# A change to a kernel

A Trainium2 kernel in Tile. Each change is traced through the code before it is run; then its result is given, and at the end why.

## The inputs

From the reference program:

~~~python
kernel_name = 'mk_gnn_preln_d1_gnn_r8_42dbf4'
_drawn_inputs = setup_inputs
def setup_inputs(seed: int=0):
    np.random.seed(seed)
    _w = jnp.asarray
    def _rec_inputs():
        import jax
        import jax.numpy as jnp
        _gk = jax.random.key(seed)
        x = -0.0003713 + 1 * jax.random.normal(jax.random.fold_in(_gk, 1), (12500, 128), jnp.float32)
        src = jax.random.randint(jax.random.fold_in(_gk, 2), (200000,), 0, 12500, jnp.int32)
        dst = jax.random.randint(jax.random.fold_in(_gk, 3), (200000,), 0, 12500, jnp.int32)
        _o = jnp.argsort(dst, stable=True)
        src = src[_o]
        dst = dst[_o]
        edge_weight = jax.random.uniform(jax.random.fold_in(_gk, 12), (200000,), jnp.float32, 0.0, 0.999999)
        return (x, src, dst, edge_weight)
    x, src, dst, edge_weight = _rec_inputs()
    def _L0_gnn_setup():
        import jax
        import jax.numpy as jnp
        import numpy as np
        N = 12500
        D = 128
        M = 200000
        TOPK = 16
        DECAY_LAMBDA = 1.0
        key = jax.random.key(seed)
        ks = jax.random.split(key, 7)
        scale = 1.0 / np.sqrt(D)
        return {'node_feats': jax.random.normal(ks[0], (N, D), jnp.float32), 'edge_index': jax.random.randint(ks[1], (2, M), 0, N, dtype=jnp.int64), 'edge_dt': jax.random.uniform(ks[2], (M,), jnp.float32), 'W_self': jax.random.normal(ks[3], (D, D), jnp.float32) * scale, 'W_msg': jax.random.normal(ks[4], (D, D), jnp.float32) * scale, 'W_Q': jax.random.normal(ks[5], (D, D), jnp.float32) * scale, 'W_K': jax.random.normal(ks[6], (D, D), jnp.float32) * scale}
    _L0_gnn_all = _L0_gnn_setup()
    _L0_gnn_in = {k: v for k, v in _L0_gnn_all.items() if k in ('W_self', 'W_msg', 'W_Q', 'W_K')}
    del _L0_gnn_all
    return {'x': x, 'src': src, 'dst': dst, 'edge_weight': edge_weight, 'L0_gnn_W_self': _L0_gnn_in['W_self'], 'L0_gnn_W_msg': _L0_gnn_in['W_msg'], 'L0_gnn_W_Q': _L0_gnn_in['W_Q'], 'L0_gnn_W_K': _L0_gnn_in['W_K']}
def setup_inputs(seed=0):
    import zlib
    import numpy as np
    out = dict(_drawn_inputs(seed))
    spreads = {}
    factors = {}
    for name, (base, spread) in spreads.items():
        noise = np.random.default_rng([zlib.crc32(name.encode()), seed]).standard_normal(out[name].shape)
        drawn = base * np.exp(spread * noise) if base else spread * noise
        out[name] = jnp.asarray(drawn.astype(out[name].dtype))
    for name, factor in factors.items():
        out[name] = (out[name] * factor).astype(out[name].dtype)
    return out
~~~

## The kernel

This version passes the check below. Parts that the changes do not touch are left out, as marked.

~~~python
import math
from contextlib import ExitStack
import concourse.bass as bass
import concourse.tile as tile
from concourse import mybir
from concourse.bass import ds
from concourse.masks import make_identity
from concourse._compat import with_exitstack
F32 = mybir.dt.float32
BF16 = mybir.dt.bfloat16
I32 = mybir.dt.int32
U32 = mybir.dt.uint32
AF = mybir.ActivationFunctionType
OP = mybir.AluOpType
AX = mybir.AxisListType
SP = mybir.EngineType.SP
PSUM = bass.MemoryType.PSUM
P = 128
TOPK = 16
EPS = 1e-5
NEG = -(2.0 ** 120)
FLOOR = -(2.0 ** 119)
GC = 14
NJ = GC + 1
KM = 40
WN = 40
HALO = 64
TAIL = 4
XT = 1024
RAW = 4
def largest_divisor(n, most):
    return max(d for d in range(1, most + 1) if n % d == 0)
PRE = 16
STEP = 8
WW = STEP * (NJ - 1) + WN
assert WW >= PRE + P
def lead(j):
    return STEP * j - PRE
def bc(ap, n):
    return ap.unsqueeze(2).to_broadcast([ap.shape[0], ap.shape[1], n])
def upper(ap):
    return ap.bitcast(BF16).rearrange("p (n two) -> p n two", two=2)[:, :, 1]
def bm(ap, n):
    return ap.unsqueeze(1).to_broadcast([ap.shape[0], n, ap.shape[1]])
# ... lines 45 to 57 left out
):
    nc = tc.nc
    N, D = x.shape
    (M,) = src.shape
    assert D == P and N >= XT and M < 1 << 24
    NT = -(-N // P)
    LAST = N - (NT - 1) * P
    CH = -(-M // P)
    G = -(-CH // GC)
    assert G > TAIL + 2
    EG = GC * P
    CPR = GC
    RW = CPR * P
    RR = -(-CH // CPR)
    RF = M // RW
    REM = M - RF * RW
    assert RR == G and RR <= P and RF > 1 and (REM == 0 or REM >= P)
    CW = GC * (G + 1)
    assert CW >= RR * CPR
    const = ctx.enter_context(tc.tile_pool(name="const", bufs=1))
    dram = ctx.enter_context(tc.tile_pool(name="dram", bufs=1, space=bass.MemoryType.DRAM))
    psum = ctx.enter_context(tc.tile_pool(name="psum", bufs=1, space=PSUM))
    h_tab = dram.tile([N + P, D], F32, name="h_tab")
    x_end = dram.tile([XT + P, D], F32, name="x_end")
    def bank(tag, bufs):
        return psum.tile([P, 512], F32, tag=tag, bufs=bufs, name=tag)
    ident = const.tile([P, P], F32, name="ident")
    ones = const.tile([P, 1], F32, name="ones")
    onerow = const.tile([1, P], F32, name="onerow")
    zrow = const.tile([1, WW], BF16, name="zrow")
    alz = [const.tile([P, NJ * (WW + STEP)], F32, name=f"alz{i}") for i in range(2)]
    sl1 = [const.tile([P, NJ, KM + 1], F32, name=f"sl1{i}") for i in range(2)]
    slots = const.tile([P, KM], F32, name="slots")
    nvec = const.tile([P, 1], F32, name="nvec")
    minus = const.tile([P, 1], F32, name="minus")
    rel = const.tile([RR, RW + P], BF16, name="rel")
    a_qk = const.tile([P, P], F32, name="a_qk")
    wselfT = const.tile([P, P], F32, name="wselfT")
    wmsgT = const.tile([P, P], F32, name="wmsgT")
    idx_all = const.tile([P, CW], I32, name="idx_all")
    dec_all = const.tile([P, CW], F32, name="dec_all")
    pd = const.tile([P, 32, G], BF16, name="pd")
    dlw = pd[:, 16:16 + NJ, :].rearrange("e j g -> e g j")
    minus_at = const.tile([32, 2, NJ, KM], BF16, name="minus_at")
    idxo = const.tile([P, TAIL], I32, name="idxo")
    row_i = const.tile([1, 2, G], I32, name="row_i")
    any_i = const.tile([1, 1], I32, name="any_i")
    uns = const.tile([1, 1], F32, name="uns")
    rows_pool = ctx.enter_context(tc.tile_pool(name="rows", bufs=1))
    chunks = [min(NJ, CH - GC * g) for g in range(G)]
    own = [min(GC, CH - GC * g) for g in range(G)]
    T = [{} for _ in range(G)]
    def gather(g, j0, j1, index, table=h_tab):
        if j0 == 0:
            T[g]["hs"] = rows_pool.tile([P, GC, D], F32, name="hs", bufs=8)
        for j in range(j0, j1):
            nc.gpsimd.indirect_dma_start(
                out=T[g]["hs"][:, j, :], out_offset=None, in_=table[0:N, :],
                in_offset=bass.IndirectOffsetOnAxis(ap=index(j), axis=0))
    PASSES = 6
    slowly = range(20, G - 2, PASSES)
    AT_A_TIME = -(-P // PASSES)
    AT_ONCE = 8
    def gather_at_once(g, table):
        gather(g, 0, own[g], lambda j: idx_all[:, GC * g + j:GC * g + j + 1], table)
    def let_go(g, k):
        j0, j1 = 2 * k, min(2 * k + 2, own[g] - (g in slowly))
        if j0 >= j1:
            return
        if k == 0:
            T[g]["ix"] = rows_pool.tile([P, GC], I32, name="ix", bufs=7)
        ix = T[g]["ix"]
        nc.vector.tensor_copy(ix[:, j0:j1], idx_all[:, GC * g + j0:GC * g + j1])
        gather(g, j0, j1, lambda j: ix[:, j:j + 1])
    def row_stats(pool, rows, n, name, between=lambda: None):
        st = pool.tile([rows.shape[0], n, 6], F32, bufs=1, name=f"st{name}")
        for t in range(n):
            if t == 3:
                between()
            nc.vector.bn_stats(st[:, t, :], rows[:, t, :])
        (m0, v0), (m1, v1) = ((st[:, :, k], st[:, :, k + 1]) for k in (1, 4))
        sm = pool.tile([rows.shape[0], n], F32, bufs=1, name=f"sm{name}")
        dm = pool.tile([rows.shape[0], n], F32, bufs=1, name=f"dm{name}")
        rs = pool.tile([rows.shape[0], n], F32, bufs=1, name=f"rs{name}")
        nc.vector.tensor_sub(dm, m0, m1)
        nc.vector.tensor_add(sm, m0, m1)
        nc.vector.scalar_tensor_tensor(dm, dm, D / 4.0, dm, op0=OP.mult, op1=OP.mult)
        nc.vector.tensor_add(rs, v0, v1)
        nc.vector.tensor_add(rs, rs, dm)
        nc.vector.tensor_scalar(rs, rs, 1.0 / D, EPS, op0=OP.mult, op1=OP.add)
        nc.scalar.sqrt(rs, rs)
        return rs, sm
    def normed(rows, n0, n1, rs, sm):
        if n0 == 0:
            nc.vector.reciprocal(rs, rs)
            nc.vector.scalar_tensor_tensor(sm, sm, -0.5, rs, op0=OP.mult, op1=OP.mult)
        for t in range(n0, n1):
            nc.scalar.activation(rows[:, t, :], rows[:, t, :], AF.Relu, bias=sm[:, t:t + 1],
                                 scale=rs[:, t:t + 1])
    def raw_stats(g):
        T[g]["raw"] = row_stats(rows_pool, T[g]["hs"], own[g], f"r{g % 2}")
    def raw_normed(g):
        normed(T[g]["hs"], 0, own[g], *T[g]["raw"])
    def raw_begun(g):
        normed(T[g]["hs"], 0, 1, *T[g]["raw"])
    def raw_finished(g, part):
        rows, (rs, sm) = T[g]["hs"], T[g]["raw"]
        if part < 3:
            normed(rows, 1 + 3 * part, 4 + 3 * part, rs, sm)
            return
        for t in range(10, own[g]):
            nc.vector.tensor_scalar(rows[:, t, :], rows[:, t, :], rs[:, t:t + 1], sm[:, t:t + 1],
                                    op0=OP.mult, op1=OP.add)
            nc.vector.tensor_scalar(rows[:, t, :], rows[:, t, :], 0.0, None, op0=OP.max)
    w0 = rows_pool.tile([P, NJ], F32, name="w0")
    zpad = rows_pool.tile([P, D], F32, name="zpad")
    later = []
    order = ctx.enter_context(ExitStack())
    order.enter_context(tc.manual_schedule())
    HP = largest_divisor(N, P)
    HT = N // HP
    sizes, left = [], HT
    for n in (5, 10, 20, 25, 25, 15):
        sizes.append(min(n, left))
        left -= sizes[-1]
    sizes = [n for n in sizes + [left] if n]
    cuts = [(a, b) for a, b in ((0, HP - HP % 16), (HP - HP % 16, HP)) if a < b]
    by_part = lambda a: a[0:N, :].rearrange("(p t) d -> p t d", t=HT)
    with tc.tile_pool(name="edges", bufs=1) as ep, ExitStack() as stage:
        prep = stage.enter_context(tc.tile_pool(name="prep", bufs=1))
        RL = HALO + RW
        src_r = ep.tile([RR, RL], I32, name="src_r")
        h0 = src_r.bitcast(F32)
        h1 = ep.tile([RR, RL], F32, name="h1")
        dst_r = ep.tile([RR, RL + P], I32, name="dst_r")
        ew_r = ep.tile([RR, RW], F32, name="ew_r")
        b_i = ep.tile([1, G], I32, name="b_i")
        bad = ep.tile([P, 4], F32, name="bad")
        row = ep.tile([1, 4, G + 1], F32, name="row")
        ws = [ep.tile([P, P], F32, name=f"w{k}_sb") for k in range(4)]
        def sixteens(a, b):
            m = b - (b - a) % 16
            return [(p, q) for p, q in ((a, m), (m, b)) if p < q]
        def load_rows(t, a):
            for p0, p1 in sixteens(0, RF):
                nc.sync.dma_start(t[p0:p1, 0:RW], a[p0 * RW:p1 * RW].rearrange("(p c) -> p c", c=RW))
            if REM:
                nc.sync.dma_start(t[RF:RF + 1, 0:REM], a[RF * RW:M].rearrange("(p c) -> p c", p=1))
                nc.sync.dma_start(t[RF:RF + 1, REM:RW], a[0:RW - REM].rearrange("(p c) -> p c", p=1))
        def to_columns(rows, lo, put):
            for j0 in range(0, CPR, 4):
                j1 = min(j0 + 4, CPR)
                pt = bank("q", 3)
                for j in range(j0, j1):
                    nc.tensor.transpose(pt[:, (j - j0) * RR:(j - j0 + 1) * RR],
                                        rows[:, lo + j * P:lo + (j + 1) * P], ident[0:RR, 0:RR])
                put(lambda t: t[:, j0:j1, :],
                    pt[:, 0:(j1 - j0) * RR].rearrange("e (j p) -> e j p", p=RR))
        load_rows(src_r, src)
        xs, t = [], 0
        for i, n in enumerate(sizes):
            xg = prep.tile([HP, n, D], F32, name=f"xg{i}")
            for a, b in cuts:
                nc.sync.dma_start(xg[a:b], by_part(x)[a:b, t:t + n, :])
            xs.append((t, n, xg))
            t += n
        for t, w in zip(ws, (w_q, w_k, w_self, w_msg)):
            nc.sync.dma_start(t, w)
        nc.sync.dma_start(b_i[:, 1:G], bass.AP(dst.tensor, dst.offset + EG - 1, [[EG, 1], [EG, G - 1]]))
        make_identity(nc, ident)
        nc.gpsimd.iota(slots, pattern=[[1, KM]], base=0, channel_multiplier=0,
                       allow_small_or_imprecise_dtypes=True)
        nc.gpsimd.iota(nvec, pattern=[[0, 1]], base=0, channel_multiplier=1,
                       allow_small_or_imprecise_dtypes=True)
        jj, eq = (alz[0][0:32, NJ * KM * k:NJ * KM * (k + 1)].rearrange("p (j k) -> p j k", k=KM) for k in range(2))
        nc.gpsimd.iota(jj, pattern=[[1, NJ], [0, KM]], base=0, channel_multiplier=0,
                       allow_small_or_imprecise_dtypes=True)
        nc.gpsimd.iota(dst_r, pattern=[[1, RL + P]], base=1 << 21, channel_multiplier=0)
        nc.gpsimd.memset(dst_r[0:1, 0:HALO], -1)
        nc.sync.dma_start(dst_r[0:1, HALO:], dst[0:RW + P].rearrange("(p c) -> p c", p=1))
        k = RF if REM else RF - 1
        for p0, p1 in sixteens(1, k):
            nc.sync.dma_start(dst_r[p0:p1, :],
                              bass.AP(dst.tensor, dst.offset + p0 * RW - HALO, [[RW, p1 - p0], [1, RL + P]]))
        nc.sync.dma_start(dst_r[k:k + 1, 0:HALO + M - k * RW], dst[k * RW - HALO:M].rearrange("(p c) -> p c", p=1))
        load_rows(ew_r, ew)
        nc.gpsimd.memset(alz[1], 0.0)
        nc.vector.memset(ones, 1.0)
        nc.vector.memset(onerow, 1.0)
        nc.vector.memset(zrow, 0.0)
# ... lines 248 to 252 left out
        for k in (15, 31):
            nc.vector.memset(pd[:, k, :], 1.0)
        nc.vector.memset(pd[:, GC:NJ, G - 1:G], 0.0)
        nc.vector.memset(dec_all[:, RR * CPR:CW], 0.0)
        nc.vector.tensor_scalar(minus, nvec, -1.0, None, op0=OP.mult)
        kk = ep.tile([32, 3], F32, name="kk")
        for w in range(2):
            nc.vector.tensor_scalar(kk[:, 0:1], nvec[0:32, :], -16.0 * w, None, op0=OP.add)
            nc.vector.tensor_scalar(kk[:, 1:2], kk[:, 0:1], 15.0, None, op0=OP.is_equal)
            nc.vector.tensor_scalar(eq, jj, kk[:, 0:1], None, op0=OP.is_equal)
            nc.vector.scalar_tensor_tensor(minus_at[:, w, :, :], bm(slots[0:32, :], NJ), kk[:, 1:2], eq,
                                           op0=OP.mult, op1=OP.subtract)
        src_f = src_r.bitcast(F32)[:, 0:RW]
        nc.vector.tensor_copy(src_f[:, 0:4 * P], src_r[:, 0:4 * P])
        nc.vector.tensor_copy(src_f[:, 4 * P:], src_r[:, 4 * P:RW])
        by_chunk = lambda t: t[:, 0:RR * CPR].rearrange("e (p j) -> e j p", j=CPR)
        to_columns(src_f, 0, lambda at, p: nc.vector.tensor_copy(at(by_chunk(idx_all)), p))
        for g in range(RAW):
            gather_at_once(g, x)
        stat = {0: row_stats(prep, xs[0][2], sizes[0], "x0")}
        def finish(i):
            t0, n, xg = xs[i]
            normed(xg, 0, n, *stat[i])
            for a, b in cuts:
                nc.sync.dma_start(by_part(h_tab)[a:b, t0:t0 + n, :], xg[a:b])
        for i in range(len(xs)):
            if i + 1 < len(xs):
                stat[i + 1] = row_stats(prep, xs[i + 1][2], sizes[i + 1], f"x{i + 1}", lambda: finish(i))
            else:
                finish(i)
        for j in range(NJ):
            nc.vector.memset(w0[:, j:j + 1], float(lead(j)))
        nc.vector.memset(alz[0], 0.0)
        for k in range(2):
            nc.vector.memset(sl1[k][:, :, KM:], 1.0)
        for g in range(2):
            raw_stats(g)
        pw = bank("s", 1)
        nc.tensor.matmul(pw[:, 0:P], lhsT=ws[0], rhs=ws[1], start=True, stop=True)
        nc.tensor.transpose(pw[:, P:2 * P], ws[2], ident)
        nc.tensor.transpose(pw[:, 2 * P:3 * P], ws[3], ident)
        nc.scalar.mul(a_qk, pw[:, 0:P], 1.0 / math.sqrt(D))
        nc.scalar.copy(wselfT, pw[:, P:2 * P])
        nc.scalar.copy(wmsgT, pw[:, 2 * P:3 * P])
        first, used, count = row[:, 0, 0:G], row[:, 1, 0:G], row[:, 2, 0:G]
        nc.vector.tensor_scalar(row[:, 0, 1:G], b_i[:, 1:G], 1.0, None, op0=OP.add)
        nc.vector.tensor_copy(used, first)
        nc.vector.tensor_sub(count, row[:, 0, 1:G + 1], first)
        nc.vector.tensor_scalar(row[:, 1, 0:G - TAIL], row[:, 0, 0:G - TAIL], float(N - P), None, op0=OP.min)
        nc.vector.tensor_copy(row_i[:, 0, :], used)
        nc.vector.tensor_scalar(row[:, 3, 0:TAIL], row[:, 0, G - TAIL:G], float(-(N - XT)), 0.0,
                                op0=OP.add, op1=OP.max)
        nc.vector.tensor_copy(row_i[:, 1, G - TAIL:G], row[:, 3, 0:TAIL])
        let_go(RAW, 0)
        pb = bank("s", 1)
        nc.tensor.matmul(pb[:, 0:G], lhsT=onerow, rhs=used, start=True, stop=True)
        nc.tensor.matmul(pb[:, G:2 * G], lhsT=onerow, rhs=count, start=True, stop=True)
        dst_f = dst_r.bitcast(F32)
        nc.vector.tensor_copy(dst_f, dst_r)
        let_go(RAW, 1)
        nc.vector.tensor_scalar(rel, dst_f[:, HALO:], dst_f[:, HALO - 1:HALO], 1.0, op0=OP.subtract, op1=OP.subtract)
        let_go(RAW, 2)
        raw_normed(0)
        nc.vector.memset(h0[:, 0:1], 0.0)
        nc.vector.tensor_tensor(h0[:, 1:RL], dst_f[:, 1:RL], dst_f[:, 0:RL - 1], op=OP.is_equal)
        let_go(RAW, 3)
        nc.vector.tensor_tensor_scan(h1, h0, h0, 0.0, op0=OP.mult, op1=OP.add)
        let_go(RAW, 4)
        raw_normed(1)
        bb = rows_pool.tile([P, 2, G], F32, name="bb")
        nc.vector.tensor_copy(bb, pb[:, 0:2 * G].rearrange("p (a g) -> p a g", a=2))
        for j0 in range(0, NJ, 4):
            j1 = min(j0 + 4, NJ)
            pt = bank("q", 3)
            for j in range(j0, j1):
                nc.tensor.matmul(pt[:, (j - j0) * RR:(j - j0 + 1) * RR], lhsT=rel[:, j * P:(j + 1) * P],
                                 rhs=upper(ident[0:RR, 0:RR]), start=True, stop=True)
            nc.vector.tensor_tensor(pd[:, 16 + j0:16 + j1, :],
                                    pt[:, 0:(j1 - j0) * RR].rearrange("e (j g) -> e j g", g=RR),
                                    bc(w0[:, j0:j1], RR), op=OP.subtract)
        to_columns(h1, HALO, lambda at, p: nc.scalar.copy(at(pd), p))
        nc.scalar.copy(pd[:, GC:NJ, 0:G - 1], pd[:, 0:1, 1:G])
        to_columns(ew_r, 0, lambda at, p: nc.scalar.activation(at(by_chunk(dec_all)), p, AF.Exp, scale=-1.0))
        let_go(RAW, 5)
        nc.vector.scalar_tensor_tensor(h0[:, HALO:RL], dst_f[:, HALO - 1:RL - 1], 0.0, dst_f[:, HALO:RL],
                                       op0=OP.add, op1=OP.is_gt, accum_out=bad[0:RR, 1:2])
        flags = ep.tile([1, 4], F32, name="flags")
        nc.vector.tensor_reduce(flags[:, 0:1], count, axis=AX.X, op=OP.max)
        nc.vector.tensor_scalar(flags[:, 0:1], flags[:, 0:1], float(P), None, op0=OP.is_gt)
        nc.vector.tensor_scalar(flags[:, 1:2], row[:, 0, G - TAIL:G - TAIL + 1], float(N - XT), None, op0=OP.is_lt)
        nc.vector.tensor_scalar(flags[:, 2:3], row[:, 0, G - TAIL - 1:G - TAIL], float(N - P), None, op0=OP.is_gt)
        nc.vector.tensor_reduce(bad[0:1, 3:4], flags[:, 0:3], axis=AX.X, op=OP.add)
        ends = rel.rearrange("g (j p) -> g j p", p=P)
        lo, hi = ends[:, :, 0], ends[:, :, P - 1]
        at_most = ep.tile([RR, 2], F32, name="at_most")
        below, out_of = (ep.tile([RR, NJ], F32, name=f"out_of{k}") for k in range(2))
        nc.vector.tensor_scalar(at_most[:, 0:1], dst_f[:, HALO - 1:HALO], -1.0, float(N - 2), op0=OP.mult, op1=OP.add)
        nc.vector.tensor_copy(at_most[:, 1:2], rel[:, EG - 1:EG])
        nc.vector.tensor_tensor(at_most[:, 0:1], at_most[:, 0:1], at_most[:, 1:2], op=OP.min)
        nc.vector.tensor_scalar(out_of, hi, at_most[:, 0:1], None, op0=OP.min)
        nc.vector.tensor_tensor(out_of, out_of, w0[0:RR, :], op=OP.subtract)
        nc.vector.tensor_scalar(out_of, out_of, WN - 0.5, None, op0=OP.is_gt)
        nc.vector.tensor_scalar(below, lo, 0.0, None, op0=OP.max)
        nc.vector.tensor_tensor(below, below, w0[0:RR, :], op=OP.subtract)
        nc.vector.scalar_tensor_tensor(out_of, below, 0.0, out_of, op0=OP.is_lt, op1=OP.max)
        nc.vector.tensor_scalar(below, lo, at_most[:, 0:1], None, op0=OP.is_le)
        nc.vector.scalar_tensor_tensor(out_of, out_of, 1.0, below, op0=OP.mult, op1=OP.mult,
                                       accum_out=bad[0:RR, 2:3])
        badc = rows_pool.tile([P, 4], F32, name="badc")
        nc.vector.tensor_copy(badc, bad)
        let_go(RAW, 6)
        t0 = ep.tile([P, TAIL], F32, name="t0")
        t1 = ep.tile([P, TAIL], F32, name="t1")
        nc.vector.tensor_scalar(t0, bb[:, 1, G - TAIL:G], nvec, float(1 << 20), op0=OP.is_le, op1=OP.mult)
        nc.vector.tensor_scalar(t1, bb[:, 0, G - TAIL:G], nvec, None, op0=OP.add)
        nc.vector.tensor_add(t1, t1, t0)
        nc.vector.tensor_copy(idxo, t1)
    def all_checked():
        pb = bank("x", 1)
        nc.tensor.matmul(pb[0:1, 0:4], lhsT=ones, rhs=badc, start=True, stop=True)
        total = rows_pool.tile([1, 1], F32, name="total")
        nc.vector.tensor_reduce(total, pb[0:1, 0:4], axis=AX.X, op=OP.add)
        nc.vector.tensor_scalar(any_i, total, 1.0, None, op0=OP.min)
        nc.vector.tensor_scalar(uns, pb[0:1, 1:2], 1.0, None, op0=OP.min)
# ... lines 377 to 381 left out
    def to_out(pool, po, hT_cols, agg, rden, x_t):
        agn = pool.tile([P, D], F32, name="agn")
        nc.scalar.activation(agn, agg, AF.Copy, scale=rden)
        nc.tensor.transpose(po[:, 0:P], agn, ident)
        aggT = pool.tile([P, P], F32, name="aggT")
        nc.scalar.copy(aggT, po[:, 0:P])
        nc.tensor.matmul(po[:, P:2 * P], lhsT=hT_cols, rhs=wselfT, start=True, stop=False)
        nc.tensor.matmul(po[:, P:2 * P], lhsT=aggT, rhs=wmsgT, start=False, stop=True)
        o = pool.tile([P, D], F32, name="o")
        nc.vector.scalar_tensor_tensor(o, po[:, P:2 * P], 0.0, x_t, op0=OP.max, op1=OP.add)
        return o
    def softmax_rest(pool, v16):
        top = pool.tile([P, 1], F32, name="top")
        nc.vector.tensor_scalar(top, v16[:, 0:1], FLOOR, None, op0=OP.max)
        nm = pool.tile([P, 1], F32, name="nm")
        nc.vector.tensor_scalar(nm, top, -1.0, None, op0=OP.mult)
        e16 = pool.tile([P, TOPK], F32, name="e16")
        den = pool.tile([P, 1], F32, name="den")
        nc.scalar.activation(e16, v16, AF.Exp, bias=nm, accum_out=den)
        rden = pool.tile([P, 1], F32, name="rden")
        nc.vector.tensor_scalar(rden, den, 0.25, None, op0=OP.max)
        nc.vector.reciprocal(rden, rden)
        return top, e16, rden
    with tc.tile_pool(name="win", bufs=2) as win:
        so = bank("s", 1)
        et = bank("e", 1)
        def rows_of(g, j):
            if j == GC - 1 and g in slowly:
                return T[g]["late"]
            return T[g]["hs"][:, j, :] if j < GC else T[g + 1]["hs"][:, 0, :]
        def start_of(g, row, most):
            return nc.values_load(row_i[0:1, row, g:g + 1], engines=[SP], min_val=0, max_val=most,
                                  skip_runtime_bounds_check_because="clamped above")
        def load_nodes(g):
            k = G - TAIL
            st = start_of(g, 0, N - P if g < k else N)
            T[g]["h_r"] = rows_pool.tile([P, D], F32, name="h_r", bufs=3)
            nc.sync.dma_start(T[g]["h_r"], h_tab[ds(st, P), :])
            T[g]["x_t"] = rows_pool.tile([P, D], F32, name="x_t", bufs=10)
            if g < k:
                nc.sync.dma_start(T[g]["x_t"], x[ds(st, P), :])
            else:
                nc.sync.dma_start(T[g]["x_t"], x_end[ds(start_of(g, 1, XT), P), :])
        def h_turned(g):
            nc.tensor.transpose(so[:, 0:P], T[g]["h_r"], ident)
        def h_turned_out(g):
            T[g]["hT"] = win.tile([P, P], F32, name="hT", bufs=8)
            nc.scalar.copy(T[g]["hT"], so[:, 0:P])
        def q_made(g):
            nc.tensor.matmul(so[:, P:2 * P], lhsT=T[g]["hT"], rhs=a_qk, start=True, stop=True)
        def q_out(g):
            T[g]["q"] = win.tile([P, D], F32, name="q", bufs=2)
            nc.scalar.copy(T[g]["q"], so[:, P:2 * P])
        def far_of(g, b):
            n0, n1 = 4 * P * b, min(4 * P * (b + 1), chunks[g] * P)
            if n0 >= n1:
                return
            if b == 0:
                T[g]["far"] = win.tile([P, NJ * P], BF16, name="far")
            pr = bank("a", 1)
            nc.tensor.matmul(pr[:, 0:n1 - n0], lhsT=upper(ident[0:RR, g:g + 1]).to_broadcast([RR, P]),
                             rhs=rel[:, n0:n1], start=True, stop=True)
            nc.scalar.activation(T[g]["far"][:, n0:n1], pr[:, 0:n1 - n0], AF.Square, bias=minus)
        def to_edges(g):
            n = chunks[g] * P
            T[g]["to_e"] = win.tile([P, NJ * P], F32, name="to_e", bufs=4)
            nc.scalar.activation(T[g]["to_e"][:, 0:n], T[g]["far"][:, 0:n], AF.Relu, bias=1.0, scale=-1.0)
        def edges_turned(g):
            pr = bank("a", 1)
            nc.tensor.matmul(pr[0:32, 0:P], lhsT=pd[:, :, g], rhs=upper(ident),
                             start=True, stop=True)
            T[g]["pdT"] = win.tile([32, P], BF16, name="pdT")
            nc.scalar.copy(T[g]["pdT"], pr[0:32, 0:P])
        def away(g, b):
            if b == 0:
                T[g]["aw"] = win.tile([P, 2 * NJ * KM], BF16, name="aw")
            n0, n1 = 400 * b, 400 * b + 400
            pr = bank("a", 1)
            nc.tensor.matmul(pr[:, 0:400], lhsT=T[g]["pdT"],
                             rhs=minus_at.rearrange("k w j s -> k (w j s)")[:, n0:n1], start=True, stop=True)
            nc.scalar.activation(T[g]["aw"][:, n0:n1], pr[:, 0:400], AF.Square)
        def places(g):
            T[g]["opo"] = win.tile([P, 2, NJ, KM], F32, name="opo", bufs=4)
            nc.scalar.activation(T[g]["opo"].rearrange("e w j s -> e (w j s)"), T[g]["aw"], AF.Relu, bias=1.0,
                                 scale=-1.0)
            T[g]["po"], T[g]["ow"] = T[g]["opo"][:, 0], T[g]["opo"][:, 1]
        def q_to_edges(g, b):
            j0, j1 = 4 * b, min(4 * b + 4, chunks[g])
            if j0 >= j1:
                return
            T[g]["pq", b] = pq = bank("q", 3)
            for j in range(j0, j1):
                nc.tensor.matmul(pq[:, (j - j0) * P:(j - j0 + 1) * P],
                                 lhsT=T[g]["to_e"][:, j * P:(j + 1) * P], rhs=T[g]["q"], start=True, stop=True)
        def scores(g, b):
            if b == 0:
                T[g]["s"] = win.tile([P, NJ], F32, name="s", bufs=4)
            for j in range(4 * b, min(4 * b + 4, chunks[g])):
                c = GC * g + j
                prod = win.tile([P, D], F32, name="prod")
                nc.vector.scalar_tensor_tensor(
                    prod, rows_of(g, j), dec_all[:, c:c + 1],
                    T[g]["pq", b][:, (j % 4) * P:(j % 4 + 1) * P],
                    op0=OP.mult, op1=OP.mult, accum_out=T[g]["s"][:, j:j + 1])
        def scores_in_slots(g):
            n = chunks[g]
            nc.vector.tensor_tensor(sl1[g % 2][:, 0:n, 0:KM], T[g]["po"][:, 0:n, :],
                                    bc(T[g]["s"][:, 0:n], KM), op=OP.mult)
        def slots_by_node(g, b):
            n = chunks[g]
            if b == 0:
                nc.tensor.matmul(et[0:KM + 1, 0:WW], lhsT=zrow[:, 0:KM + 1], rhs=zrow, start=True, stop=False)
            for j in range(5 * b, min(5 * b + 5, n)):
                nc.tensor.matmul(et[0:KM + 1, STEP * j:STEP * j + WN], lhsT=sl1[g % 2][:, j, :],
                                 rhs=T[g]["ow"][:, j, :], start=False, stop=(j == n - 1))
        def slots_out(g):
            T[g]["eT"] = win.tile([KM + 1, P], F32, name="eT")
            nc.scalar.copy(T[g]["eT"], et[0:KM + 1, PRE:PRE + P])
        def node_by_slots(g):
            nc.tensor.transpose(et[:, 256:256 + KM + 1], T[g]["eT"], ident[0:KM + 1, 0:KM + 1])
        def best(g):
            pt = et[:, 256:256 + KM + 1]
            ell = win.tile([P, KM], F32, name="ell")
            nc.vector.tensor_scalar(ell, slots, pt[:, KM:KM + 1], NEG, op0=OP.is_ge, op1=OP.mult)
            nc.vector.tensor_add(ell, ell, pt[:, 0:KM])
            T[g]["v16"] = v16 = win.tile([P, TOPK], F32, name="v16")
            rest = win.tile([P, KM], F32, name="rest")
# ... lines 509 to 512 left out
            T[g]["km"] = km = win.tile([P, KM + 3], F32, name="km")
# ... lines 514 to 517 left out
        def sum_of_exps(g):
            T[g]["e16"] = win.tile([P, TOPK], F32, name="e16")
            T[g]["den"] = win.tile([P, 1], F32, name="den")
            nc.scalar.activation(T[g]["e16"], T[g]["v16"], AF.Exp, bias=T[g]["km"][:, KM:KM + 1],
                                 accum_out=T[g]["den"])
        def one_over_sum(g):
            T[g]["rden"] = rden = win.tile([P, 1], F32, name="rden", bufs=4)
            nc.vector.tensor_scalar(rden, T[g]["den"], 0.25, None, op0=OP.max)
            nc.vector.reciprocal(rden, rden)
        def kept_to_edges(g):
            T[g]["px"] = px = psum.tile([P, NJ + 1, 64], F32, tag="x", bufs=1, name="x")
            for j in range(chunks[g]):
                nc.tensor.matmul(px[:, j, 0:KM + 3], lhsT=upper(T[g]["to_e"][:, j * P:(j + 1) * P]),
                                 rhs=upper(T[g]["km"]), start=True, stop=True)
        def on_edges(g):
            n, px = chunks[g], T[g]["px"]
            T[g]["up"] = up = win.tile([P, NJ], F32, name="up", bufs=3)
            nc.vector.tensor_reduce(up[:, 0:n], px[:, 0:n, KM:KM + 3], axis=AX.X, op=OP.add)
            nc.vector.tensor_add(up[:, 0:n], up[:, 0:n], T[g]["s"][:, 0:n])
            nc.vector.tensor_scalar(up[:, 0:n], up[:, 0:n], 0.0, None, op0=OP.min)
            mine = win.tile([P, NJ, KM], F32, name="mine", bufs=1)
            nc.vector.tensor_tensor(mine[:, 0:n, :], px[:, 0:n, 0:KM], T[g]["po"][:, 0:n, :], op=OP.mult)
            T[g]["kept"] = kept = win.tile([P, NJ], F32, name="kept", bufs=3)
            nc.vector.tensor_reduce(kept[:, 0:n], mine[:, 0:n, :], axis=AX.X, op=OP.add)
        def exps(g):
            n = chunks[g]
            nc.scalar.activation(T[g]["up"][:, 0:n], T[g]["up"][:, 0:n], AF.Exp)
        def weights(g):
            n, kept = chunks[g], T[g]["kept"]
            nc.vector.tensor_tensor(kept[:, 0:n], T[g]["up"][:, 0:n], kept[:, 0:n], op=OP.mult)
            nc.vector.tensor_tensor(alz[g % 2].rearrange("e (j w) -> e j w", w=WW + STEP)[:, 0:n, 0:WN],
                                    T[g]["ow"][:, 0:n, :], bc(kept[:, 0:n], WN), op=OP.mult)
        def sums(g, part, at=None):
            n = chunks[g]
            if part == 0:
                T[g]["pa"] = et[:, 384:384 + P] if at is None else at
            half = n // 2
            for j in range(half) if part == 0 else range(half, n):
                nc.tensor.matmul(T[g]["pa"], lhsT=alz[g % 2][:, WW * j + PRE:WW * j + PRE + P],
                                 rhs=rows_of(g, j), start=(j == 0), stop=(j == n - 1))
        def sums_out(g):
            T[g]["agn"] = win.tile([P, D], F32, name="agn")
            nc.scalar.activation(T[g]["agn"], T[g]["pa"], AF.Copy, scale=T[g]["rden"])
        def sums_turned(g):
            nc.tensor.transpose(so[:, 2 * P:3 * P], T[g]["agn"], ident)
        def sums_turned_out(g):
            T[g]["aggT"] = win.tile([P, P], F32, name="aggT")
            nc.scalar.copy(T[g]["aggT"], so[:, 2 * P:3 * P])
        def products(g):
            nc.tensor.matmul(so[:, 3 * P:4 * P], lhsT=T[g]["hT"], rhs=wselfT, start=True, stop=False)
            nc.tensor.matmul(so[:, 3 * P:4 * P], lhsT=T[g]["aggT"], rhs=wmsgT, start=False, stop=True)
        def output(g):
            T[g]["o"] = win.tile([P, D], F32, name="o")
            nc.vector.scalar_tensor_tensor(T[g]["o"], so[:, 3 * P:4 * P], 0.0, T[g]["x_t"],
                                           op0=OP.max, op1=OP.add)
        def store(g):
            if g < G - TAIL:
                nc.sync.dma_start(out[ds(start_of(g, 0, N - P), P), :], T[g]["o"])
            else:
                k = g - (G - TAIL)
                nc.gpsimd.indirect_dma_start(
                    out=out[:, :], out_offset=bass.IndirectOffsetOnAxis(ap=idxo[:, k:k + 1], axis=0),
                    in_=T[g]["o"], in_offset=None, bounds_check=N - 1, oob_is_err=False)
        def some_rows(g, part):
            c = GC * g + GC - 1
            if part == 0:
                T[g]["late"] = win.tile([P, D], F32, name="late")
                T[g]["late_i"] = win.tile([1, P], I32, name="late_i")
                nc.sync.dma_start(T[g]["late_i"], src[c * P:(c + 1) * P].rearrange("(o p) -> o p", o=1))
            last = min(AT_A_TIME * (part + 1), P)
            for e in range(AT_A_TIME * part, last, AT_ONCE):
                f = min(e + AT_ONCE, last)
                _, numbers = nc.values_load_multi_w_load_instructions(
                    T[g]["late_i"][0:1, e:f], engines=[SP], min_val=0, max_val=N - 1,
                    skip_runtime_bounds_check_because="nodes' numbers")
                for k, st in enumerate(numbers):
                    nc.sync.dma_start(T[g]["late"][e + k:e + k + 1, :], h_tab[ds(st, 1), :])
        def at(g, stage, *args):
            if 0 <= g < G:
                stage(g, *args)
        for i in range(-3, G - 1):
            at(i + 3, load_nodes)
# ... lines 600 to 602 left out
            if i == 8:
                nc.sync.dma_start(h_tab[N:N + P, :], zpad)
                nc.sync.dma_start(x_end[XT:XT + P, :], zpad)
                nc.sync.dma_start(x_end[0:XT, :], x[N - XT:N, :])
            def raw(part):
                if i in (1, 2):
                    raw_finished(i + 1, part)
            def more(k):
                if i in (-1, 0, 1):
                    g = i + 6
                else:
                    g, k = (i + 4, k + 2) if k < 5 else (i + 5, k - 5)
                    if g < 8:
                        return
                if i >= -1 and g < G:
                    let_go(g, k)
# ... lines 619 to 628 left out
            at(i + 1, far_of, 1)
            raw(0)
            for b in range(3):
                at(i - 1, slots_by_node, b)
# ... lines 633 to 637 left out
            at(i - 1, slots_out)
            raw(1)
            at(i, q_to_edges, 2)
            at(i + 1, far_of, 3)
            raw(2)
            at(i + 2, h_turned)
            at(i, scores, 0)
# ... lines 645 to 665 left out
            at(i + 1, places)
            at(i, scores, 3)
            at(i, scores_in_slots)
            if i == 0:
                raw_stats(2)
                raw_stats(3)
                raw_begun(2)
                raw_begun(3)
            if i in (1, 2):
                raw_finished(i + 1, 3)
            more(6)
            at(i + 2, q_made)
            if i > 0 and later:
                later.pop(0)()
        L = G - 1
        blocks = -(-chunks[L] // 4)
        def turned(g):
            sums_turned(g)
            sums_turned_out(g)
        def begun(g):
            sums(g, 0, bank("a", 1)[:, 0:P])
        def all_slots(g):
            for b in range(3):
                slots_by_node(g, b)
            slots_out(g)
        def kept_on_edges(g):
            one_over_sum(g)
            on_edges(g)
            exps(g)
        def written(g):
            output(g)
            store(g)
# ... lines 698 to 755 left out
    GR = 4
    GP = largest_divisor(M // GR, P)
    GE = GR * GP
    NCHUNK = M // GE
    NB = NT + 1
    assert NCHUNK * GE == M and NB <= P
    with tc.tile_pool(name="gen", bufs=1) as gen, tc.If(nc.values_load(
            any_i[0:1, 0:1], min_val=0, max_val=1,
            skip_runtime_bounds_check_because="0 or 1") > 0):
        iot = gen.tile([P, TOPK + GE], F32, name="iot")
        nc.gpsimd.iota(iot, pattern=[[1, TOPK + GE]], base=0, channel_multiplier=0,
                       allow_small_or_imprecise_dtypes=True)
        cand = gen.tile([P, TOPK + GE], F32, name="cand")
        csrc = gen.tile([P, TOPK + GE], F32, name="csrc")
        v16 = gen.tile([P, TOPK], F32, name="v16g")
        gT = gen.tile([P, P], F32, name="gTg")
        hTt = gen.tile([P, P], F32, name="hTt")
        nid_t = gen.tile([P, 1], F32, name="nid_t")
        rows_i = gen.tile([1, 3, NT], I32, name="rows_i")
        nid_g = gen.tile([P, NT], F32, name="nid_g")
# ... lines 776 to 781 left out
        pos = gen.tile([NB, 1], F32, name="pos")
        nc.vector.memset(pos, 0.0)
        bound = gen.tile([NB, 1], F32, name="bound")
# ... lines 785 to 787 left out
        while step:
            probe = gen.tile([NB, 1], I32, name="probe")
            nc.vector.tensor_scalar(probe, pos, float(step - 1), float(M - 1), op0=OP.add, op1=OP.min)
            seen = gen.tile([NB, 1], I32, name="seen")
# ... lines 792 to 794 left out
            less = gen.tile([NB, 1], F32, name="less")
            nc.vector.tensor_scalar(less, seen, bound, None, op0=OP.is_lt)
            inside = gen.tile([NB, 1], F32, name="inside")
# ... lines 798 to 802 left out
        row = gen.tile([1, 4, NT + 1], F32, name="grow")
        lo, hi, clo, chi = row[:, 0, 0:NT], row[:, 0, 1:NB], row[:, 1, 0:NT], row[:, 2, 0:NT]
# ... lines 805 to 815 left out
        def chunk(k):
            k = nc.s_assert_within(k, 0, NCHUNK - 1,
                                   skip_runtime_bounds_check_because="the loop ends at NCHUNK or before")
            e_i = gen.tile([GR, GP], I32, name="ge_i")
            nc.sync.dma_start(e_i, src[ds(k * GE, GE)].rearrange("(c p) -> c p", p=GP))
            e_w = gen.tile([GR, GP], F32, name="ge_w")
            nc.sync.dma_start(e_w, ew[ds(k * GE, GE)].rearrange("(c p) -> c p", p=GP))
            dstb = gen.tile([P, GE], I32, name="gdstb")
            nc.sync.dma_start(dstb, dst[ds(k * GE, GE)].partition_broadcast(P))
            srcb = gen.tile([P, GE], I32, name="gsrcb")
            nc.sync.dma_start(srcb, src[ds(k * GE, GE)].partition_broadcast(P))
            e_f = gen.tile([GR, GP], F32, name="ge_f")
# ... lines 828 to 831 left out
            idx = gen.tile([GP, GR], I32, name="gidx")
            nc.vector.tensor_copy(idx, pe[0:GP, 0:GR])
            dec = gen.tile([GP, GR], F32, name="gdec")
            nc.scalar.activation(dec, pe[0:GP, 64:64 + GR], AF.Exp, scale=-1.0)
            hs = gen.tile([GP, GR, D], F32, name="ghs")
# ... lines 837 to 843 left out
            hdT = gen.tile([P, GE], F32, name="ghdT")
# ... lines 845 to 847 left out
            mask = gen.tile([P, GE], BF16, name="gmask")
# ... lines 849 to 851 left out
            at = gen.tile([P, TOPK], U32, name="gat")
            rest = gen.tile([P, TOPK + GE], F32, name="grest")
# ... lines 854 to 858 left out
            at_f = gen.tile([P, TOPK], F32, name="gat_f")
            nc.vector.tensor_copy(at_f, at)
            new = gen.tile([P, TOPK], F32, name="gnew")
# ... lines 862 to 866 left out
        def known(field, T, most, engines=None):
            more = {} if engines is None else {"engines": engines}
            return nc.values_load(rows_i[0:1, field, ds(T, 1)], min_val=0, max_val=most,
                                  skip_runtime_bounds_check_because="clamped above", **more)
        with tc.For_i(0, NT, 1) as T:
            n0 = known(0, T, N - P)
            nc.vector.tensor_copy(nid_t, nid_g[:, ds(T, 1)])
            h_r = gen.tile([P, D], F32, name="gh_r")
            nc.sync.dma_start(h_r, h_tab[ds(n0, P), :])
            x_t = gen.tile([P, D], F32, name="gx_t")
# ... lines 877 to 888 left out
            idx = gen.tile([P, TOPK], I32, name="gidx16")
            nc.vector.tensor_copy(idx, csrc[:, 0:TOPK])
            agg = gen.tile([P, D], F32, name="gagg")
            nc.vector.memset(agg, 0.0)
            for j in range(TOPK):
                hj = gen.tile([P, D], F32, name="ghj", bufs=4)
# ... lines 895 to 900 left out
_INS = ["x", "src", "dst", "edge_weight", "L0_gnn_W_self", "L0_gnn_W_msg", "L0_gnn_W_Q", "L0_gnn_W_K"]
def kernel(**inputs):
# ... lines 903 to 909 left out
    for name in _INS:
        a = _np.ascontiguousarray(inputs[name])
        arrays[f"in_{name}_dram"] = a
        args.append(nc.dram_tensor(f"in_{name}_dram", a.shape, _mybir.dt.from_np(a.dtype), kind="ExternalInput").ap())
    shape = arrays["in_x_dram"].shape
    args.append(nc.dram_tensor("out_0_dram", shape, F32, kind="ExternalOutput").ap())
# ... lines 916 to 920 left out
~~~

## The check

Each version is built for the chip and then run in the instruction-level simulator with its race detector on. The run must end, and the outputs must be finite and agree with the reference within bounds. A version can fail by a data race, a semaphore race, a deadlock, NaN or inf, wrong values, a read of memory that it has not written, or a refusal by the build. The simulator fills memory that was never written with NaN and refuses most reads of bytes that still belong to an earlier tile. Tile gives a tile its slot at its first write; tiles of one tag take their slots in the order in which the code first writes them, while other ready work may be reordered; a deadlock over slots is found when the kernel is built.

## Change 1, to the kernel above

~~~diff
--- before.py
+++ after.py
@@ -108,7 +108,7 @@
     own = [min(GC, CH - GC * g) for g in range(G)]
     T = [{} for _ in range(G)]
     def gather(g, j0, j1, index, table=h_tab):
-        if j0 == 0:
+        if "hs" not in T[g]:
             T[g]["hs"] = rows_pool.tile([P, GC, D], F32, name="hs", bufs=8)
         for j in range(j0, j1):
             nc.gpsimd.indirect_dma_start(
@@ -157,18 +157,20 @@
     def raw_stats(g):
         T[g]["raw"] = row_stats(rows_pool, T[g]["hs"], own[g], f"r{g % 2}")
     def raw_normed(g):
-        normed(T[g]["hs"], 0, own[g], *T[g]["raw"])
+        normed(T[g]["hs"], 0, 9, *T[g]["raw"])
+    def raw_on_dve(g, n0):
+        rows, (rs, sm) = T[g]["hs"], T[g]["raw"]
+        for t in range(n0, own[g]):
+            nc.vector.tensor_scalar(rows[:, t, :], rows[:, t, :], rs[:, t:t + 1], sm[:, t:t + 1],
+                                    op0=OP.mult, op1=OP.add)
+            nc.vector.tensor_scalar(rows[:, t, :], rows[:, t, :], 0.0, None, op0=OP.max)
     def raw_begun(g):
         normed(T[g]["hs"], 0, 1, *T[g]["raw"])
     def raw_finished(g, part):
-        rows, (rs, sm) = T[g]["hs"], T[g]["raw"]
         if part < 3:
-            normed(rows, 1 + 3 * part, 4 + 3 * part, rs, sm)
-            return
-        for t in range(10, own[g]):
-            nc.vector.tensor_scalar(rows[:, t, :], rows[:, t, :], rs[:, t:t + 1], sm[:, t:t + 1],
-                                    op0=OP.mult, op1=OP.add)
-            nc.vector.tensor_scalar(rows[:, t, :], rows[:, t, :], 0.0, None, op0=OP.max)
+            normed(T[g]["hs"], 1 + 3 * part, 4 + 3 * part, *T[g]["raw"])
+        else:
+            raw_on_dve(g, 10)
     w0 = rows_pool.tile([P, NJ], F32, name="w0")
     zpad = rows_pool.tile([P, D], F32, name="zpad")
     later = []
@@ -183,8 +185,7 @@
     sizes = [n for n in sizes + [left] if n]
     cuts = [(a, b) for a, b in ((0, HP - HP % 16), (HP - HP % 16, HP)) if a < b]
     by_part = lambda a: a[0:N, :].rearrange("(p t) d -> p t d", t=HT)
-    with tc.tile_pool(name="edges", bufs=1) as ep, ExitStack() as stage:
-        prep = stage.enter_context(tc.tile_pool(name="prep", bufs=1))
+    with tc.tile_pool(name="prep", bufs=1) as prep, tc.tile_pool(name="edges", bufs=1) as ep:
         RL = HALO + RW
         src_r = ep.tile([RR, RL], I32, name="src_r")
         h0 = src_r.bitcast(F32)
@@ -204,15 +205,18 @@
             if REM:
                 nc.sync.dma_start(t[RF:RF + 1, 0:REM], a[RF * RW:M].rearrange("(p c) -> p c", p=1))
                 nc.sync.dma_start(t[RF:RF + 1, REM:RW], a[0:RW - REM].rearrange("(p c) -> p c", p=1))
-        def to_columns(rows, lo, put):
+        def to_columns(rows, lo, put, banks=(("q", 3),)):
             for j0 in range(0, CPR, 4):
                 j1 = min(j0 + 4, CPR)
-                pt = bank("q", 3)
+                pt = bank(*banks[j0 // 4 % len(banks)])
                 for j in range(j0, j1):
                     nc.tensor.transpose(pt[:, (j - j0) * RR:(j - j0 + 1) * RR],
                                         rows[:, lo + j * P:lo + (j + 1) * P], ident[0:RR, 0:RR])
                 put(lambda t: t[:, j0:j1, :],
                     pt[:, 0:(j1 - j0) * RR].rearrange("e (j p) -> e j p", p=RR))
+        EARLY = 4
+        idx_0 = ep.tile([P, EARLY], I32, name="idx_0")
+        nc.sync.dma_start(idx_0, src[0:EARLY * P].rearrange("(j p) -> p j", p=P))
         load_rows(src_r, src)
         xs, t = [], 0
         for i, n in enumerate(sizes):
@@ -241,7 +245,7 @@
                               bass.AP(dst.tensor, dst.offset + p0 * RW - HALO, [[RW, p1 - p0], [1, RL + P]]))
         nc.sync.dma_start(dst_r[k:k + 1, 0:HALO + M - k * RW], dst[k * RW - HALO:M].rearrange("(p c) -> p c", p=1))
         load_rows(ew_r, ew)
-        nc.gpsimd.memset(alz[1], 0.0)
+        gather(0, 0, EARLY, lambda j: idx_0[:, j:j + 1], x)
         nc.vector.memset(ones, 1.0)
         nc.vector.memset(onerow, 1.0)
         nc.vector.memset(zrow, 0.0)
@@ -267,7 +271,8 @@
         nc.vector.tensor_copy(src_f[:, 4 * P:], src_r[:, 4 * P:RW])
         by_chunk = lambda t: t[:, 0:RR * CPR].rearrange("e (p j) -> e j p", j=CPR)
         to_columns(src_f, 0, lambda at, p: nc.vector.tensor_copy(at(by_chunk(idx_all)), p))
-        for g in range(RAW):
+        gather(0, EARLY, own[0], lambda j: idx_all[:, j:j + 1], x)
+        for g in range(1, RAW):
             gather_at_once(g, x)
         stat = {0: row_stats(prep, xs[0][2], sizes[0], "x0")}
         def finish(i):
@@ -276,6 +281,8 @@
             for a, b in cuts:
                 nc.sync.dma_start(by_part(h_tab)[a:b, t0:t0 + n, :], xg[a:b])
         for i in range(len(xs)):
+            if i + 2 == len(xs):
+                nc.vector.memset(alz[1], 0.0)
             if i + 1 < len(xs):
                 stat[i + 1] = row_stats(prep, xs[i + 1][2], sizes[i + 1], f"x{i + 1}", lambda: finish(i))
             else:
@@ -313,12 +320,20 @@
         nc.vector.tensor_scalar(rel, dst_f[:, HALO:], dst_f[:, HALO - 1:HALO], 1.0, op0=OP.subtract, op1=OP.subtract)
         let_go(RAW, 2)
         raw_normed(0)
+        others = (("a", 1), ("e", 1), ("x", 1))
+        to_columns(ew_r, 0, lambda at, p: nc.scalar.activation(at(by_chunk(dec_all)), p, AF.Exp, scale=-1.0),
+                   others)
         nc.vector.memset(h0[:, 0:1], 0.0)
-        nc.vector.tensor_tensor(h0[:, 1:RL], dst_f[:, 1:RL], dst_f[:, 0:RL - 1], op=OP.is_equal)
+        quarters = [(a, min(a + RL // 4, RL)) for a in range(0, RL, RL // 4)]
+        for a, b in quarters:
+            nc.vector.tensor_tensor(h0[:, max(a, 1):b], dst_f[:, max(a, 1):b], dst_f[:, max(a, 1) - 1:b - 1],
+                                    op=OP.is_equal)
         let_go(RAW, 3)
-        nc.vector.tensor_tensor_scan(h1, h0, h0, 0.0, op0=OP.mult, op1=OP.add)
+        for a, b in quarters:
+            nc.vector.tensor_tensor_scan(h1[:, a:b], h0[:, a:b], h0[:, a:b],
+                                         0.0 if a == 0 else h1[:, a - 1:a], op0=OP.mult, op1=OP.add)
         let_go(RAW, 4)
-        raw_normed(1)
+        raw_begun(1)
         bb = rows_pool.tile([P, 2, G], F32, name="bb")
         nc.vector.tensor_copy(bb, pb[:, 0:2 * G].rearrange("p (a g) -> p a g", a=2))
         for j0 in range(0, NJ, 4):
@@ -330,9 +345,9 @@
             nc.vector.tensor_tensor(pd[:, 16 + j0:16 + j1, :],
                                     pt[:, 0:(j1 - j0) * RR].rearrange("e (j g) -> e j g", g=RR),
                                     bc(w0[:, j0:j1], RR), op=OP.subtract)
-        to_columns(h1, HALO, lambda at, p: nc.scalar.copy(at(pd), p))
+        raw_on_dve(0, 9)
+        to_columns(h1, HALO, lambda at, p: nc.scalar.copy(at(pd), p), others)
         nc.scalar.copy(pd[:, GC:NJ, 0:G - 1], pd[:, 0:1, 1:G])
-        to_columns(ew_r, 0, lambda at, p: nc.scalar.activation(at(by_chunk(dec_all)), p, AF.Exp, scale=-1.0))
         let_go(RAW, 5)
         nc.vector.scalar_tensor_tensor(h0[:, HALO:RL], dst_f[:, HALO - 1:RL - 1], 0.0, dst_f[:, HALO:RL],
                                        op0=OP.add, op1=OP.is_gt, accum_out=bad[0:RR, 1:2])
@@ -438,7 +453,7 @@
                 return
             if b == 0:
                 T[g]["far"] = win.tile([P, NJ * P], BF16, name="far")
-            pr = bank("a", 1)
+            pr = bank("q", 3) if g == 0 else bank("a", 1)
             nc.tensor.matmul(pr[:, 0:n1 - n0], lhsT=upper(ident[0:RR, g:g + 1]).to_broadcast([RR, P]),
                              rhs=rel[:, n0:n1], start=True, stop=True)
             nc.scalar.activation(T[g]["far"][:, n0:n1], pr[:, 0:n1 - n0], AF.Square, bias=minus)
@@ -456,7 +471,7 @@
             if b == 0:
                 T[g]["aw"] = win.tile([P, 2 * NJ * KM], BF16, name="aw")
             n0, n1 = 400 * b, 400 * b + 400
-            pr = bank("a", 1)
+            pr = bank("q", 3) if g == 0 else bank("a", 1)
             nc.tensor.matmul(pr[:, 0:400], lhsT=T[g]["pdT"],
                              rhs=minus_at.rearrange("k w j s -> k (w j s)")[:, n0:n1], start=True, stop=True)
             nc.scalar.activation(T[g]["aw"][:, n0:n1], pr[:, 0:400], AF.Square)
@@ -605,7 +620,7 @@
                 nc.sync.dma_start(x_end[XT:XT + P, :], zpad)
                 nc.sync.dma_start(x_end[0:XT, :], x[N - XT:N, :])
             def raw(part):
-                if i in (1, 2):
+                if i in (0, 1, 2):
                     raw_finished(i + 1, part)
             def more(k):
                 if i in (-1, 0, 1):
@@ -671,7 +686,7 @@
                 raw_stats(3)
                 raw_begun(2)
                 raw_begun(3)
-            if i in (1, 2):
+            if i in (0, 1, 2):
                 raw_finished(i + 1, 3)
             more(6)
             at(i + 2, q_made)
~~~

### Trace

1. The diff, hunk by hunk.
 - `gather`: the `hs` tile (8 slots) is created when `"hs" not in T[g]`.
 - `raw_normed` covers rows 0..8 on ScalarE. New `raw_on_dve(g, n0)` does the remaining rows on VectorE. `raw_finished` uses it for part 3.
 - Pools: `prep` opens before `edges`.
 - `to_columns` takes `banks`. New `idx_0` [128, 4] is loaded from `src`.
 - The `alz[1]` memset moves from GpSimd to VectorE, into the loop over `xs`. An early `gather(0, 0, 4)` is added, and `gather(0, 4, own[0])` later.
 - The `dec_all` columns move earlier, onto tags `a`, `e`, `x`. `h0` and the scan are cut into `quarters`.
 - `raw_normed(1)` becomes `raw_begun(1)`. `raw_on_dve(0, 9)` is added. The `h1` columns use `others`.
 - `far_of` and `away` use tag `q` for g = 0.
 - `raw(part)` and the part 3 call now also run at i = 0, for g = 1.

2. Sizes. M = 200000 gives CH = 1563, G = 112, RW = 1792, RR = 112, RF = 111, REM = 1088, RL = 1856. HP = 125, HT = 100, and `sizes` = 5, 10, 20, 25, 25, 15, so there are six groups.

3. Is `hs` created once, before use? For g = 0 the early call makes it and the second call finds it. For g = 1..3 `gather_at_once` makes it. For g = 4 `let_go(RAW, 0)` comes first. For g = 5..7 `more(0)` is first, and from g = 8 on `(i + 5, k - 5)` supplies k = 0 before the next trip's k = 2. The creation order 0, 1, 2, ... is unchanged.

4. Does `idx_0` hold the right nodes? `"(j p) -> p j"` puts `src[128*j + e]` at partition e, column j, which is chunk j of group 0 and what `idx_all[:, j]` holds. Columns 4..13 come from `idx_all` after its `to_columns`. All 14 rows are filled before `raw_stats(0)`.

5. Is `alz[1]` zeroed before its reader? `i + 2 == len(xs)` is met at i = 4. The first use is `weights(1)`, far later. `jj` and `eq` live in `alz[0]`, so nothing there is disturbed.

6. Do the quarters give the same scan? RL // 4 = 464, so the cuts are 0, 464, 928, 1392, 1856. The first `is_equal` writes 1..463 from `dst_f[1:464]` and `dst_f[0:463]`; the second writes 464..927 from `463:927` in the second operand; the last ends at 1856. Column 0 comes from the memset. The scan's second piece starts with state `h1[:, 463:464]`, written by the first piece. That is a same-engine read of a [P, 1] scalar, which the Trainium skill's VectorE page warns is stale without a semaphore. Tile sees the dependency on `h1` and supplies the wait. The values match.

7. PSUM: `q` 3 banks, `s` 1, `a` 1, `e` 1, `x` with [128, 16, 64] F32 = 4096 bytes, 2 banks: 8 in all. The new `bank("x", 1)` of 2048 bytes fits that slot. Each `to_columns` call given `others` makes four tiles, over a, e, x, a, and each is evacuated by its `put` before the tag's next tile is written. Columns: 4 * 112 = 448 of 512. `et` and `px` come later. For g = 0, `far_of` and `away` take `q` tiles that are evacuated at once by ScalarE, and `q_to_edges(0)` follows. This closes.

8. Moving the `dec_all` columns: `ew_r` has been loaded and `ident` made. `h0` aliases `src_r`, whose transposes are tracked readers. No fault there.

9. Group 0's rows: `raw_normed(0)` runs `reciprocal` and the `sm` product, then rows 0..8. `raw_on_dve(0, 9)` does 9..13 with the same `rs` and `sm`. Its last read precedes the window loop.

10. Group 1's rows. `raw_begun(1)` does row 0, which `scores(0, 3)` reads as `T[1]["hs"][:, 0, :]`. At i = 0 parts 0, 1, 2 do rows 1..9 and part 3 does rows 10..13. `scores(1, ...)` starts at i = 1. Values would be right, if the statistics are still there.

11. Are they? `raw_stats` builds `row_stats(rows_pool, ..., f"r{g % 2}")`, with `sm` and `rs` allocated `bufs=1` under `smr{g % 2}` and `rsr{g % 2}`. So `raw_stats(1)` and `raw_stats(3)` share one slot each for `smr1` and `rsr1`. The loop body at i = 0 reads, in order:
 `raw_stats(2)`, `raw_stats(3)`, `raw_begun(2)`, `raw_begun(3)`, then `raw_finished(i + 1, 3)`, now `raw_finished(1, 3)`, that is `raw_on_dve(1, 10)`.
That last call reads `rs[:, t:t + 1]` and `sm[:, t:t + 1]` of `T[1]["raw"]` for t = 10..13.

12. Before the change, group 1's last read was `raw_normed(1)` in the prologue, so the slot was free at i = 0. Now the old `smr1` and `rsr1` tiles are held until the VectorE reads in `raw_on_dve(1, 10)`. A tile's release depends on all its accessors. The first write of the new `smr1` is `nc.vector.tensor_add(sm, m0, m1)` in `raw_stats(3)`, and it needs that release. It stands earlier on the same VectorE stream than the reads it waits for.

13. Could the reads be moved ahead? They depend only on group 1's rows and statistics, so no data edge forbids it. But the body is under `tc.manual_schedule()`, whose name says the written order is kept, and VectorE's queue is strict FIFO. In that order the write waits for a read queued behind it. The `r0` pair is safe: group 0's last reads are in step 9. At i = 1 and i = 2 `raw_finished(2, 3)` and `raw_finished(3, 3)` are followed by no further `raw_stats`.

14. Could it instead be a stale read? The slot is not handed over until every accessor is done, so the cycle comes before any overwritten value is read.

15. Weighing: the other edits close (scan pieces, early indices, PSUM tags, `alz[1]`). The slot cycle on `smr1` and `rsr1` at i = 0 is met at build time on the written order. The only escape is a scheduler that lifts the group 1 work over `raw_stats(3)`. The forecast is a deadlock over slots.

Verdict before the run: it deadlocks (chance of passing: 8 in 100).

### Result

The version deadlocked.

~~~text
DeadlockException: Deadlock detected!
Tile h_r_1639 (needed by I-1640, InstDMACopy from kernel.py::434) is waiting for a slot of tag 'h_r' (without tag= or offset=, a tile's tag is its name) of pool 'rows' (bufs=3); all of that tag's slots are held by h_r_1060, h_r_1279, h_r_1462.
Tile a_1308 (needed by I-1309, InstMatmult from kernel.py::457) is waiting for a slot of tag 'a' (without tag= or offset=, a tile's tag is its name) of pool 'psum' (bufs=1); all of that tag's slots are held by a_1298.
Tile smr1_1244 (needed by I-1248, InstTensorTensor from kernel.py::143) is waiting for a slot of tag 'smr1' (without tag= or offset=, a tile's tag is its name) of pool 'rows' (bufs=1); all of that tag's slots are held by smr1_725.
If the tiles on a line above must be live at the same time, raise bufs= for their tag or give some of them another tag.
  line 931, in kernel: with _tile.TileContext(nc) as tc:
~~~

## Trying a fix

Steps 11 to 13 found it: smr1_1244 is the `sm` tile of `raw_stats(3)`, first written by I-1248, and smr1_725 is that of group 1, whose reads in `raw_finished(1, 3)` stand later on VectorE. Those reads must come first; the h_r and a lines follow from the stall.

~~~diff
--- before.py
+++ after.py
@@ -682,4 +682,6 @@
             at(i, scores, 3)
             at(i, scores_in_slots)
+            if i in (0, 1, 2):
+                raw_finished(i + 1, 3)
             if i == 0:
                 raw_stats(2)
@@ -687,6 +689,4 @@
                 raw_begun(2)
                 raw_begun(3)
-            if i in (0, 1, 2):
-                raw_finished(i + 1, 3)
             more(6)
             at(i + 2, q_made)
~~~

At i = 0 the reads of group 1's `rs` and `sm` now all precede `raw_stats(3)`: parts 0 to 2 on ScalarE are written earlier, and part 3 on VectorE comes just before. At i = 1 and 2 only one of the two blocks runs, so their order is unchanged. No tile or memory is added. The remaining risk is a second slot cycle in the moved PSUM tags or in left-out lines, hidden by this one. Chance of passing: 88 in 100.

The patched version passed the check.

The run confirms that the written order at i = 0 was the fault, and that no second slot cycle lay behind it; the patched version was not run on a chip. The patch cures the fault and keeps every part of the change. It gives up having `raw_stats(2)` and `raw_stats(3)` ahead of group 1's rows 10 to 13. Only `raw_stats(3)`, which writes the `r1` pair, had to come after those rows. A second slot for tags `smr1` and `rsr1` was another place to mend.

## Why change 1 failed

The deciding rule is that a slot passes on only after all accessors of its tile, as the message and Tile's release rule have it; under `tc.manual_schedule()` a reader written later on the same engine is not brought forward. In the passing kernel `raw_normed(1)` made every read of group 1's statistics in the prologue, before `raw_stats(3)`.

On a chip. The build stops while the instructions are being ordered, so no program exists and nothing reaches a chip.

The trace in hindsight. Steps 11 and 12 decided it, and both hold.

Step 13 rested partly on a guess, `manual_schedule()` "whose name says the written order is kept"; the result bears it out, since group 1's reads were not lifted over the write. Step 14's choice of a cycle over a stale read is also borne out.

Step 15's "the other edits close" agrees with the patched version, which passed with all of them in place, though no run tested one alone.

To carry over. When a change postpones the last accesses of a tile, check that under a kept order they still stand before the first write of the tile that needs its slot. With `bufs=1` that is the next tile of the tag, and names built with `g % 2` decide which tile is next.
